# A change to a kernel

A Trainium2 kernel in Tile. Each change is traced through the code before it is run; then its result is given, and at the end why.

## The inputs

From the reference program:

~~~python
kernel_name = 'mk_hybrid_d2_jaxref_r8_6826d5'
~~~

The reference program's inputs, by name, type and shape:

~~~text
L0_attn_a_x: float32 [4, 1024, 128]
L0_attn_a_w_att_val: float32 [16, 8, 8]
L0_attn_a_wv_w: float32 [128, 128]
L0_attn_a_wv_b: float32 [128]
L0_attn_a_out_w: float32 [128, 128]
L0_attn_a_out_b: float32 [128]
L0_attn_b_norm1_w: float32 [128]
L0_attn_b_norm2_w: float32 [128]
L0_attn_b_g_wq: float32 [128, 128]
L0_attn_b_g_kv_down: float32 [128, 32]
L0_attn_b_g_k_up: float32 [32, 32]
L0_attn_b_g_v_up: float32 [32, 32]
L0_attn_b_g_wo: float32 [128, 128]
L0_attn_b_l_wq: float32 [128, 128]
L0_attn_b_l_wk: float32 [128, 32]
L0_attn_b_l_wv: float32 [128, 32]
L0_attn_b_l_wo: float32 [128, 128]
L0_ffn_W1: float32 [128, 512]
L0_ffn_b1: float32 [512]
L0_ffn_W2: float32 [512, 128]
L0_ffn_b2: float32 [128]
L1_attn_a_Wq: float32 [128, 128]
L1_attn_a_bq: float32 [128]
L1_attn_a_Wk: float32 [128, 16]
L1_attn_a_bk: float32 [16]
L1_attn_a_Wv: float32 [128, 16]
L1_attn_a_bv: float32 [16]
L1_attn_a_Wo: float32 [128, 128]
L1_attn_a_bo: float32 [128]
L1_attn_b_Wq: float32 [128, 128]
L1_attn_b_Wk: float32 [128, 64]
L1_attn_b_Wv: float32 [128, 64]
L1_attn_b_Wo: float32 [128, 128]
L1_attn_b_head_scales: float32 [8]
L1_attn_b_head_dirs: float32 [8, 3]
L1_ffn_gate_w: float32 [8, 128]
L1_ffn_rms_w: float32 [128]
L1_ffn_W1: float32 [8, 352, 128]
L1_ffn_W2: float32 [8, 352, 128]
L1_ffn_W3: float32 [8, 128, 352]
~~~

## The kernel

This version passes the check below. Parts that the changes do not touch are left out, as marked.

~~~python
import math
from contextlib import ExitStack
import numpy as np
import concourse.bass as bass
import concourse.tile as tile
from concourse import mybir
from concourse.bass import IndirectOffsetOnAxis, ds
from concourse.masks import make_identity
F32 = mybir.dt.float32
FR = mybir.dt.float32r
BF = mybir.dt.bfloat16
I32 = mybir.dt.int32
AF = mybir.ActivationFunctionType
ALU = mybir.AluOpType
AX = mybir.AxisListType
PSUM = bass.MemoryType.PSUM
DRAM = bass.MemoryType.DRAM
B = 4
T = 1024
E = 128
H = 512
NT = 8
NH = 4
LN_EPS = 1e-5
RMS_EPS = 1e-6
RSQRT_MAGIC = float(0x5F3759DF)
NEG = -1.0e30
RS8 = 1.0 / math.sqrt(8.0)
DMIN = 1e-28
class Builder:
    def __init__(self, nc, tc, ctx, aps, nb, exact):
        self.nc, self.tc, self.aps, self.nb, self.exact = nc, tc, aps, nb, exact
        self.n = 0
        self.lane = "M"
        pool = lambda name, bufs, **k: ctx.enter_context(tc.tile_pool(name=name + ("x" if exact else ""), bufs=bufs, **k))
        self.base = pool("base", 1)
        self.sm = pool("sm", 2)
        self.mem = pool("mem", 1)
        self.dram = pool("dram", 1, space=DRAM)
        self.psum = pool("psum", 1, space=PSUM)
        self.rings = {"s": "012", "o": "3", "sl": "4", "ol": "5", "mP": "6", "mE": "7"}
        self.ringn = dict.fromkeys(self.rings, 0)
        self.ident = self.base.tile([128, 128], F32, name="ident")
        make_identity(nc, self.ident)
        self.zero = self.base.tile([128, 1], F32, name="zero")
        nc.vector.memset(self.zero, 0.0)
        one = self.t("E.R", [1, 128], FR)
        nc.vector.tensor_scalar(one, self.zero[0:1].broadcast_to([1, 128]), 1.0, None, ALU.add)
        self.one = self.dt([1, T], "one")
        self.dma(self.one.rearrange("p (o n) -> p o n", n=128), one.rearrange("p (o n) -> p o n", o=1).broadcast_to([1, T // 128, 128]))
        if not exact:
            self.ok = self.base.tile([128, 128], F32, name="ok")
            nc.gpsimd.memset(self.ok, 1.0)
        self.x = self.base.tile([128, nb, NT, E], F32, name="xres")
        for b in range(nb):
            for h in range(2):
                self.dma(self.xh(b, h), aps["x"][b, H * h : H * h + H].rearrange("(t p) e -> p t e", p=128))
        self.st, self.wst, self.bst, self.xo = {}, {}, {}, {}
        self.kpn = self.qsn = self.en = 0
    def nm(self, s):
        self.n += 1
        return f"{s}_{self.n}"
    def t(self, tag, shape, dt=F32):
        return self.mem.tile(shape, dt, tag=tag, name=self.nm(tag.replace(".", "")))
    def s(self, tag, shape, dt=F32):
        tag = tag + self.lane
        return self.sm.tile(shape, dt, tag=tag, name=self.nm(tag))
    def dt(self, shape, name):
        n = self.nm("d" + name)
        return self.dram.tile(shape, F32, tag=n, name=n)
    def bank(self, ring, shape=(128, 512)):
        r = self.rings[ring]
        tag = "b" + r[self.ringn[ring] % len(r)]
        self.ringn[ring] += 1
        return self.psum.tile(list(shape), F32, tag=tag, name=self.nm(tag))
    def dma(self, out, in_):
        fix = lambda a: a.bitcast(F32) if a.dtype == FR else a
        self.nc.sync.dma_start(fix(out), fix(in_))
    def load(self, name, tag=None):
        ap = self.aps[name]
        t = self.t(tag or "c." + name, list(ap.shape))
        self.dma(t, ap)
        return t
    def bcast(self, name, tag=None):
        ap = self.aps[name]
        n = ap.shape[0]
        t = self.t(tag or "c." + name, [128, n])
        self.dma(t, ap.rearrange("(o n) -> o n", o=1).broadcast_to([128, n]))
        return t
    def split(self, name, tags, tmp):
        t = self.load(name, tmp)
        hi, lo = (self.t(x, list(t.shape), FR) for x in tags)
        self.nc.vector.tensor_copy(hi, t)
        self.nc.vector.tensor_tensor(lo, t, hi.bitcast(F32), ALU.subtract)
        return hi, lo
    def clear(self, x, eng=None):
        (eng or self.nc.vector).tensor_copy(x, self.zero[0 : x.shape[0]].broadcast_to(list(x.shape)))
    def rsqrt(self, v, n, scale, eps, tag, pool=True):
# ... lines 99 to 104 left out
        eng.tensor_scalar(hv, ve, -0.5, None, ALU.mult)
        eng.tensor_scalar(y.bitcast(I32), ve.bitcast(I32), -0.5, RSQRT_MAGIC, ALU.mult, ALU.add)
        for _ in range(3):
            eng.tensor_tensor(a, y, y, ALU.mult)
# ... lines 109 to 115 left out
    def stats(self, x):
        nc = self.nc
        st = self.s("bnst", [128, NH, 6])
        mv = self.s("bnmv", [128, NH, 2])
        for t in range(NH):
            nc.vector.bn_stats(st[:, t], x[:, t])
        for t in range(NH):
            nc.vector.bn_aggr(mv[:, t], st[:, t])
        return mv
    def layernorm(self, x, y):
        nc = self.nc
        mv = self.stats(x)
        rstd = self.rsqrt(mv[:, :, 1], NH, 1.0, LN_EPS, "ln")
        for t in range(NH):
            nc.vector.tensor_scalar(y[:, t], x[:, t], mv[:, t, 0:1], rstd[:, t : t + 1], ALU.subtract, ALU.mult)
        return mv, rstd
    def rms_scaled(self, y, ms, u):
        r = self.rsqrt(ms, NH, 1.0, RMS_EPS, "ln")
        for t in range(NH):
            self.nc.vector.tensor_scalar(u[:, t], y[:, t], r[:, t : t + 1], None, ALU.mult)
    def ms_of_ln(self, mv, rstd):
        eng = self.nc.gpsimd
        ms = self.s("ms", [128, NH])
        eng.tensor_tensor(ms, rstd, rstd, ALU.mult)
        eng.tensor_tensor(ms, ms, mv[:, :, 1], ALU.mult)
        return ms
    def xh(self, b, h):
        return self.x[:, b, 4 * h : 4 * h + 4]
    def add_bias(self, b, h, bias):
        x = self.xh(b, h)
        self.nc.gpsimd.tensor_tensor(x, x, bias.rearrange("p (o e) -> p o e", o=1).broadcast_to([128, NH, E]), ALU.add)
    def transpose4(self, y, lo=0, n=128, ring="mP"):
        p = self.bank(ring)
        for i in range(4):
            self.nc.tensor.transpose(p[0:n, 128 * i : 128 * i + 128], y[:, i, lo : lo + n], self.ident)
        return p
    def split_psum(self, p, n, tags, pad=None, act=True):
        nc = self.nc
        w = H if pad is None else H + sum(pad)
        o = 0 if pad is None else pad[0]
        if len(tags) == 2:
            hi, lo = self.t(tags[0], [n, w], FR), self.t(tags[1], [n, w], FR)
        else:
            hl = self.t(tags[0], [64 + n, w], FR)
            hi, lo = hl[0:n], hl[64 : 64 + n]
        if pad is not None:
            for x in (hi, lo):
                for a, z in ((0, pad[0]), (o + H, w)):
# ... lines 164 to 171 left out
    def mm3(self, out, wh, wl, xh, xl):
        mm = self.nc.tensor.matmul
        mm(out, wh, xh, start=True, stop=False)
        mm(out, wl, xh, start=False, stop=False)
        mm(out, wh, xl, start=False, stop=True)
    def out_proj(self, b, h, oF, w, ring="mE"):
        p = self.bank(ring, (128, 4, 128))
        for i in range(4):
            self.nc.tensor.matmul(p[:, i], oF[:, 128 * i : 128 * i + 128], w, start=True, stop=True)
        x = self.xh(b, h)
        self.nc.vector.tensor_tensor(x, p, x, ALU.add)
    def scratch(self, parts, nh, hd, name, w, d=None, at=0):
        if d is None:
            d = self.dt([nh, len(parts), hd, w], name)
        for i, x in enumerate(parts):
            self.dma(d[:, i, :, at : at + x.shape[1]], x)
        return d
    def ffn_setup(self):
        self.w1 = self.split("ffn_w1", ("F.w1h", "F.w1l"), "E.y")
        self.b1 = self.load("ffn_b1")
        self.w2 = self.load("ffn_w2", "F.w2")
        self.b2 = self.bcast("ffn_b2")
    def ffn(self, b, h, act):
# ... lines 195 to 201 left out
        for q in range(2):
            s = slice(256 * q, 256 * q + 256)
            hT = self.t("E.hT", [128, 4, 256])
            for c2 in range(2):
# ... lines 206 to 210 left out
                for i in range(2):
# ... lines 212 to 214 left out
                    else:
                        nc.vector.tensor_scalar(hT[:, c], p[:, i], self.b1[:, c : c + 1], 0.0, ALU.add, ALU.max)
                yield 1.5
            p = self.bank("mE", (128, 2, 128))
# ... lines 219 to 224 left out
    def wide_setup(self):
        self.kp = []
        for i in range(3):
            a, b = self.t(f"K{i}a", [128, 3, T], FR), self.t(f"K{i}b", [128, T], FR)
            self.kp.append([a[:, 0], a[:, 1], a[:, 2], b])
        a, b = self.t("Qa", [128, 3, T], FR), self.t("Qb", [128, T], FR)
        self.qs = [[a[:, 0], a[:, 1]], [a[:, 2], b]]
        self.qa = a
# ... lines 233 to 244 left out
    def load_q(self, d, p, dm=None):
# ... lines 246 to 248 left out
        src = d.rearrange("(s p c) i d n -> p (c i d) s n", s=2, p=2)[p]
        sh = None if dm is None else dm.rearrange("(s p c) n -> p c s n", s=2, p=2)[p]
        if i == 0:
            self.dma(self.qa[0:96, 0:2], src)
            if sh is not None:
                self.dma(self.qa[96:100, 0:2], sh)
        else:
            for s in range(2):
                self.dma(q[s][0:96], src[:, s])
                if sh is not None:
                    self.dma(q[s][96:100], sh[:, s])
        return q
    def load_k(self, d, n=3):
        k = self.kp[self.kpn % n]
        self.kpn += 1
        for c in range(4):
            self.dma(k[c][24 * c : 24 * c + 24], d[c].rearrange("i d n -> (i d) n"))
        return k
    def absq(self, st, h, q, tag):
        a = self.t(tag, [128, H], FR)
        self.nc.vector.scalar_tensor_tensor(a, q, -1.0, q, ALU.mult, ALU.max)
        st["aq", h] = a
    def absmax(self, st, h, k, n):
        nc = self.nc
        if h == 0:
            st["km"] = self.s(f"km{n}", [n, 4])
        nc.vector.tensor_reduce(st["km"][:, 2 * h : 2 * h + 1], k, AX.X, ALU.max)
        nc.vector.tensor_reduce(st["km"][:, 2 * h + 1 : 2 * h + 2], k, AX.X, ALU.min)
        if h == 1:
            km, kn = self.s(f"ka{n}", [n, 1]), self.s(f"kb{n}", [n, 4])
            nc.vector.scalar_tensor_tensor(kn, st["km"], -1.0, st["km"], ALU.mult, ALU.max)
            nc.vector.tensor_reduce(km, kn, AX.X, ALU.max)
            return km
    def bound(self, st, km, tag):
        nc = self.nc
        A = self.s("A", [128, 16], FR)
        n = self.bones.shape[1]
        A = A[:, 0:n]
        nc.vector.tensor_scalar(A, self.bones, km, None, ALU.mult)
        st["dm"] = self.dt([n, T], "dm")
        for h in range(2):
            p = self.bank("mP")
            nc.tensor.matmul(p[0:n], A, st["aq", h], start=True, stop=True)
            m = self.t(tag, [n, H], FR)
            nc.vector.tensor_scalar(m, p[0:n], -1.0, None, ALU.mult)
            self.dma(st["dm"][:, H * h : H * h + H], m)
    def wide_max(self, st):
        nc = self.nc
        mx = self.t("M.oU", [128, 16, NT])
        for p in range(2):
            q = self.load_q(st["dq"], p)
            for s in range(2):
                g = 2 * s + p
                k = self.load_k(st["dk"][4 * g : 4 * g + 4])
                for c in range(4):
                    for t in range(NT):
                        m2 = self.s("m2", [128, 2])
                        for i in range(2):
                            ps = self.bank("s")
                            nc.tensor.matmul(ps, q[s][0:96, 128 * t : 128 * t + 128], k[c][0:96, H * i : H * i + H], start=True, stop=True)
                            nc.vector.tensor_reduce(m2[:, i : i + 1], ps, AX.X, ALU.max)
                        nc.vector.tensor_tensor(mx[:, 4 * g + c, t : t + 1], m2[:, 0:1], m2[:, 1:2], ALU.max)
        pt = self.bank("o", (128, 128))
        nc.tensor.transpose(pt, mx.rearrange("p h t -> p (h t)"), self.ident)
        m = self.t("M.nmx", [128, 128], FR)
        nc.vector.tensor_scalar(m, pt, -1.0, None, ALU.mult)
        st["dm"] = self.dt([16, T], "dm")
        self.dma(st["dm"].rearrange("h (t q) -> (h t) q", q=128), m)
    def wide(self, st, kof, qof, vof, causal, KR):
        nc = self.nc
        d = st["do"] = self.dt([8, 2, 2, 8, T], "do")
        for p in range(2):
            oU = self.t("M.oU", [128, T])
            kk = [kof(2 * s + p) for s in range(2)]
            qq = qof(p)
            for half in range(2):
                po = self.bank("o")
                ktiles = range(4 * half + 4) if causal else range(NT)
                units = [(s, j, c) for s in range(2) for j in ktiles for c in range(4)]
                es = {}
                offs = lambda j: max(0, 128 * (j - 4 * half)) if causal else 0
                def pv(s, j):
                    off = offs(j)
                    for c in range(4):
                        nc.tensor.matmul(
                            po[32 * c : 32 * c + 32, off:], vof(s, p, c, j), es.pop((s, j, c))[:, off:],
                            start=(s, j) == (0, 0), stop=(s, j) == (1, ktiles[-1]),
                            tile_position=(0, 32 * c), skip_group_check=True,
                        )
                for n, (s, j, c) in enumerate(units):
                    off = offs(j)
                    qoff = min(off, 256)
                    ps = self.bank("s")
                    nc.tensor.matmul(
                        ps[:, qoff:], kk[s][c][0:KR, 128 * j : 128 * j + 128],
                        qq[s][0:KR, 512 * half + qoff : 512 * half + 512], start=True, stop=True,
                    )
                    e = self.er[self.en % len(self.er)]
                    self.en += 1
                    nc.scalar.activation(e[:, off:], ps[:, off:], AF.Exp, scale=RS8)
                    if causal and j >= 4 * half:
                        blk = e[:, off : off + 128]
                        nc.gpsimd.affine_select(out=blk, in_=blk, pattern=[[1, 128]], compare_op=ALU.is_ge, fill=0.0, base=0, channel_multiplier=-1)
                    es[(s, j, c)] = e
                    if n % 4 == 3 and n >= 7:
                        pv(*units[n - 4][:2])
                    if n % 4 == 3:
                        yield 2.1 * (512 - off * 0.7) / 512
                pv(*units[-1][:2])
                nc.vector.tensor_copy(oU[:, 512 * half : 512 * half + 512], po)
            self.dma(d[:, :, p].rearrange("a b x n -> (a b) x n"), oU)
    def wide_epi(self, st, b, wo, check):
        nc = self.nc
        d = st["do"]
        D = self.t("E.D", [128, 128])
        R = self.t("E.R", [128, 128])
        oG = self.t("E.oG", [128, T])
        Rb = self.t("E.Rb", [128, T])
        dr = self.dt([16, T], "dr")
        for p in range(2):
            self.dma(D[64 * p : 64 * p + 64], d[:, 1, p, 0].rearrange("cs (q n) -> cs q n", q=8))
        self.dma(oG, d[:, 0].rearrange("cs p x n -> cs (p x) n"))
        yield 5
        if check:
            self.range_check(D, R)
        nc.vector.reciprocal(R, D)
        for p in range(2):
            self.dma(dr.rearrange("(cs p) (q n) -> p cs q n", p=2, q=8)[p], R[64 * p : 64 * p + 64])
        yield 4
        self.dma(Rb, dr.rearrange("a (o n) -> a o n", o=1).broadcast_to([16, 8, T]))
        yield 5
        for h in range(2):
            s = slice(H * h, H * h + H)
            nc.vector.tensor_tensor(oG[:, s], oG[:, s], Rb[:, s], ALU.mult)
            self.out_proj(b, h, oG[:, s], wo)
            yield 2
    def range_check(self, D, g):
        n = D.shape[0]
        self.nc.gpsimd.tensor_scalar(g, D, DMIN, None, ALU.is_ge)
        self.nc.gpsimd.tensor_tensor(self.ok[0:n], self.ok[0:n], g, ALU.mult)
    def a_setup(self):
        nc = self.nc
        self.aaw = self.split("aa_w", ("AC.0", "AC.1"), "P.y")
        self.aa_wv = self.load("aa_wv", "AC.2")
        self.aa_bv = self.bcast("aa_bv", "AC.3")
        self.aa_wo = self.load("aa_wo", "AC.4")
        self.aa_bo = self.bcast("aa_bo", "AC.5")
        self.bones = self.load("c_bones", "c.bones")
        va = [self.t(x, [128, n, 8, 48]) for x, n in (("Va", NT), ("Vb", 6), ("Vc", 2))]
        for x in va:
            nc.gpsimd.memset(x, 0.0)
            for i in (8, 40):
                nc.vector.memset(x[:, :, :, i : i + 1], 1.0)
        self.va = lambda b, j: va[0][:, j] if b % 2 == 0 else va[1][:, j] if j < 6 else va[2][:, j - 6]
    def a_ring(self):
        t = self.t("L16", [128, 8, 512])
        self.er = [t[:, i] for i in range(8)]
    def a_pro(self, b, h):
        nc = self.nc
        y = self.t("P.y", [128, NH, E])
        self.layernorm(self.xh(b, h), y)
        self.add_bias(b, h, self.aa_bo)
        yield 4
        p = self.transpose4(y)
        kh = self.t("P.y", [128, H], FR)
        kl = self.t("P.lo", [128, H], FR)
        yT = self.t("P.uT", [128, H])
        nc.vector.tensor_copy(yT, p)
        nc.scalar.copy(kh, yT)
        nc.gpsimd.tensor_tensor(kl, yT, kh.bitcast(F32), ALU.subtract)
        yield 3
        pq = self.bank("mP")
        self.mm3(pq, *self.aaw, kh, kl)
        qh, ql = self.split_psum(pq, 128, ("P.u", "P.r1"), act=False)
        yield 3
        st = self.st.setdefault(b, {})
        st["dq"] = self.scratch((qh, qh, ql), 16, 8, "dq", T, st.get("dq"), H * h)
        st["dk"] = self.scratch((kh, kl, kh), 16, 8, "dk", T, st.get("dk"), H * h)
        pv = self.bank("mP", (128, 4, 128))
        for i in range(4):
            nc.tensor.matmul(pv[:, i], yT[:, 128 * i : 128 * i + 128], self.aa_wv, start=True, stop=True)
        bv = self.aa_bv.rearrange("p (s qc d) -> p s qc d", s=2, qc=8)
# ... lines 431 to 435 left out
        yield 3
        if not self.exact:
            self.absq(st, h, qh.bitcast(F32), ("P.qkv", "P.k")[h])
            km = self.absmax(st, h, yT, 128)
# ... lines 440 to 443 left out
    def a_main(self, b):
        st = self.st[b]
        if self.exact:
            self.wide_max(st)
        vof = lambda s, p, c, j: self.va(b, j)[:, 4 * p + c, 16 * s : 16 * s + 32]
        yield from self.wide(
            st, lambda g: self.load_k(st["dk"][4 * g : 4 * g + 4]), lambda p: self.load_q(st["dq"], p, st["dm"]), vof, False, 100
        )
    def a_epi(self, b):
        return self.wide_epi(self.st[b], b, self.aa_wo, not self.exact)
    def fold(self, w, scale):
        self.nc.vector.tensor_scalar(w, w, scale, None, ALU.mult)
    def g_setup(self):
        nc = self.nc
        self.gw = self.t("c.gw", [128, 256])[:, 0:192]
        self.dma(self.gw[:, 0:128], self.aps["ab_gwq"])
        dn = self.load("ab_down", "P.y")
        up = self.load("ab_up", "P.uT")
        p = self.bank("mP", (128, 64))
        nc.tensor.matmul(p, dn, up, start=True, stop=True)
        nc.vector.tensor_copy(self.gw[:, 128:192], p)
# ... lines 465 to 476 left out
    def g_ring(self):
        a, b = self.t("K1a", [128, 6, 512]), self.t("K1b", [128, 2, 512])
        self.er = [a[:, i] for i in range(6)] + [b[:, i] for i in range(2)]
    def qkv_rope(self, u, w, rope, h):
# ... lines 481 to 485 left out
        for t2 in range(2):
            p = self.bank("mP", (128, 2, 192))
            for i in range(2):
                t = 2 * t2 + i
# ... lines 490 to 502 left out
        ss = self.s("ss", [128, NH * 20])
        nc.vector.tensor_reduce(ss, sq.rearrange("p t (h d) -> p (t h) d", d=8), AX.X, ALU.add)
        yield 3
        rs = self.rsqrt(ss, NH * 20, 1.0 / 8, RMS_EPS, "qn", False)
# ... lines 507 to 534 left out
    def g_main(self, b):
        st = self.st[b]
        k = self.load_k(st["dk"], 1)
        vof = lambda s, p, c, j: self.vg[:, b % 2, j, c, 16 * s : 16 * s + 32]
        yield from self.wide(st, lambda g: k, lambda p: self.load_q(st["dq"], p), vof, True, 96)
    def g_epi(self, b):
        return self.wide_epi(self.st[b], b, self.gwo, False)
# ... lines 542 to 565 left out
    def win_setup(self):
        nc = self.nc
        fr = self.t("Vb", [128, 2048], FR)
        self.wq = [fr[:, 1024 * i : 1024 * i + 1024].rearrange("p (g q) -> p g q", g=4) for i in range(2)]
        fr = self.t("Va", [128, 3072], FR)
        self.wk = {}
        f32 = self.t("L16", [128, 4096])
# ... lines 573 to 578 left out
        for q in self.wq:
            self.clear(q[64:128].rearrange("p g q -> p (g q)"))
            nc.vector.tensor_copy(
                q[0:64].rearrange("p g (m q) -> p (g m) q", q=64),
                self.ident[0:64, 0:64].rearrange("p (o q) -> p o q", o=1).broadcast_to([64, 16, 64]),
            )
        for i, (n, mask) in enumerate((("l", "c_maskl"), ("a", "c_maska"))):
            k = fr[:, 1536 * i : 1536 * i + 1536].rearrange("p (c m k) -> p c m k", c=4, m=4)
            self.wk[n] = k
            m = self.t("L.m", [64, 96])
            self.dma(m, self.aps[mask])
            self.clear(k[64:128].rearrange("p c m k -> p (c m k)"))
            nc.vector.tensor_copy(
# ... lines 592 to 597 left out
            nc.vector.memset(wv, 0.0)
            nc.vector.memset(wv[:, 0:2, :, 8:9], 1.0)
            nc.vector.memset(wv[:, 2:4, :, 24:25], 1.0)
        self.vT = self.t("vT", [64, T + 32])
        nc.vector.memset(self.vT[0:32, 0:32], 0.0)
        for a in (0, T + 16):
            nc.vector.memset(self.vT[32:48, a : a + 16], 0.0)
    def win_v(self, st, h, p, r, n, bias):
        nc = self.nc
        o = self.vT[r : r + n, st["back"] + H * h : st["back"] + H * h + H]
        if bias is None:
            nc.vector.tensor_copy(o, p[0:n])
        else:
            nc.vector.tensor_scalar(o, p[r : r + n], bias, None, ALU.add)
    def win_scratch(self, st, h, qh, ql, kh, kl, nk):
        st["dq"] = self.scratch((qh, qh, ql), 16, 8, "dqw", T, st.get("dq"), H * h)
        st["dk"] = self.scratch((kh, kl, kh), nk, 8, "dkw", T + 32, st.get("dk"), 0 if h == 0 else st["back"] + H)
    def win_max(self, st, wk):
        nc = self.nc
        wq = self.wq
        mx = self.s("mxw", [64, 4, 4, 4])
        for pr in range(2):
            for g in range(4):
                for m in range(4):
                    ps = self.bank("sl", (128, 2, 96))
                    nc.tensor.matmul(ps[0:64], wq[pr][0:112, g, 64 * m : 64 * m + 64], wk[0:112, 2 * pr : 2 * pr + 2, m], start=True, stop=True)
                    nc.vector.tensor_reduce(mx[:, 2 * pr : 2 * pr + 2, g, m], ps[0:64], AX.X, ALU.max)
        pt = self.bank("sl", (64, 64))
        nc.tensor.transpose(pt, mx.rearrange("p c g m -> p (c g m)"), self.ident[0:64, 0:64])
        nm = self.s("nmw", [64, 64], FR)
        nc.vector.tensor_scalar(nm, pt, -1.0, None, ALU.mult)
        d = self.dt([64, 64], "dmw")
        self.dma(d, nm)
        for pr in range(2):
            self.dma(wq[pr][112:114], d.rearrange("(pr c g m) q -> pr c g (m q)", pr=2, c=2, g=4)[pr])
    def win_epi(self, b, half, wo, check):
        nc = self.nc
        D = self.t("L.D", [64, 128])
        R = self.t("L.R", [64, 128])
        oUf = self.oUw.rearrange("p g q n -> p (g q n)")
        self.dma(D, oUf.rearrange("(a x) n -> a x n", x=16)[:, 8])
        if check:
            self.range_check(D, R)
        nc.vector.reciprocal(R, D)
        dr = self.dt([8, 1024], "drw")
        self.dma(dr.rearrange("a (q n) -> (a q) n", q=8), R)
        self.dma(self.Rbw, dr.rearrange("a (o n) -> a o n", o=1).broadcast_to([8, 16, 1024]))
        yield 0
        nc.vector.tensor_tensor(oUf, oUf, self.Rbw, ALU.mult)
        d = self.dt([2, 2, 4, 8, 1024], "dow")
        for c in range(4):
            self.dma(d[:, :, c].rearrange("s x d n -> (s x) d n"), oUf[32 * c : 32 * c + 32])
        yield 0
        for s in range(2):
            self.dma(
                self.oFw.rearrange("p (q s n) -> p s q n", q=2, s=2)[:, s],
                d[s, 0].rearrange("c d (g q n) -> (c d g) q n", g=4, q=2),
            )
        self.out_proj(b, half, self.oFw, wo)
    def win_main(self, b, kind, scale, wo, edge, shift):
        nc = self.nc
        st = self.wst[kind, b]
        nk = st["dk"].shape[0]
        wq, wk = self.wq, self.wk[kind]
        WR = 114 if shift else 112
        r, n = (0, 32) if kind == "l" else (32, 16)
        dq = st["dq"].rearrange("(g pr c) i d n -> pr (c i d) g n", g=4, pr=2)
        dm = st["dm"].rearrange("(g pr c) n -> pr c g n", g=4, pr=2) if shift and not self.exact else None
        def load(qt, pr):
            self.dma(wq[pr][64:112], dq[pr][:, :, 256 * qt : 256 * qt + 256])
            for c in (2 * pr, 2 * pr + 1):
                src = st["dk"][c * nk // 4].rearrange("i d n -> (i d) n")
                win = bass.AP(src.tensor, src.offset + 256 * qt, [list(src.ap[0]), [64, 4], [1, 96]])
                self.dma(wk[64 + 24 * (c % 2) : 88 + 24 * (c % 2), c], win)
            if dm is not None:
                self.dma(wq[pr][112:114], dm[pr][:, :, 256 * qt : 256 * qt + 256])
        def values(qt):
            wv = self.wv[self.wvn % 2]
            self.wvn += 1
            pv = self.bank("sl", (128, 4, n))
            for m in range(4):
                o = 256 * qt + 64 * m
                nc.tensor.transpose(pv[0:96, m], self.vT[r : r + n, o : o + 96], self.ident[r : r + n, r : r + n])
            for s in range(2):
                src = pv[0:96, 2 * s : 2 * s + 2].rearrange("p m (j o d) -> p m j o d", o=1, d=8).broadcast_to([96, 2, nk, 4 // nk, 8])
# ... lines 683 to 686 left out
        def pv(po, wv, pr, mm, s, e):
            for i in range(2):
                c = 2 * pr + i
                nc.tensor.matmul(
                    po[32 * c : 32 * c + 32, 256 * mm : 256 * mm + 256], wv[:, 2 * s + mm, c, :], e[0:96, 256 * i : 256 * i + 256],
                    start=(mm, s) == (0, 0), stop=(mm, s) == (1, 1), tile_position=(0, 32 * c), skip_group_check=True,
                )
# ... lines 694 to 698 left out
        for qt in range(4):
            half, q2 = qt // 2, qt % 2
            if shift and self.exact:
                self.win_max(st, wk)
            po = self.bank("ol")
            late = None
            for pr in range(2):
                for mm in range(2):
                    for s in range(2):
# ... lines 708 to 717 left out
                        if edge and qt == 0 and m == 0:
                            nc.gpsimd.memset(e[0:32], 0.0)
                        if late is not None:
                            pv(po, wv, *late)
                        late = (pr, mm, s, e)
# ... lines 723 to 727 left out
            wv = nwv
            if epi is not None and q2 == 0:
                for _ in epi:
                    yield 1
# ... lines 732 to 735 left out
            if q2 == 1:
                epi = self.win_epi(b, half, wo, shift and not self.exact)
                next(epi)
                yield 1
# ... lines 740 to 742 left out
    def l_main(self, b):
        return self.win_main(b, "l", RS8, self.lwo, True, False)
    def la_setup(self):
        self.lawq = self.split("la_wq", ("AC.0", "AC.1"), "L.m")
        self.lawkv = self.split("la_wkv", ("AC.2", "AC.3"), "L.m")
        self.lawo = self.load("la_wo", "AC.4")
        self.labo = self.bcast("la_bo", "AC.5")
        self.labq = self.load("la_bq")
        self.labkv = self.load("la_bkv")
        self.laex = self.load("c_laex")
        if self.exact:
            return
        self.bones = self.load("c_bones", "c.bones")
    def la_pro(self, b, h):
# ... lines 757 to 763 left out
        yield 2
        p = self.bank("mP")
        self.mm3(p, *self.lawq, yh, yl)
        qh = self.t("P.u", [128, H], FR)
        ql = self.t("P.r1", [128, H], FR)
        nc.scalar.activation(qh, p, AF.Identity, bias=self.labq)
        nc.vector.scalar_tensor_tensor(ql, p, self.labq, qh.bitcast(F32), ALU.add, ALU.subtract)
        yield 2
        if not self.exact:
            self.absq(st, h, qh.bitcast(F32), ("P.qkv", "P.uT")[h])
        p = self.bank("mP")
        self.mm3(p[0:48], *self.lawkv, yh, yl)
        kk = self.t("P.k", [80, H + 16], FR)
        kh, kl = kk[0:16], kk[64:80]
        o = 16 if h == 0 else 0
# ... lines 779 to 784 left out
        self.win_scratch(st, h, qh, ql, kh, kl, 2)
        if not self.exact:
            km = self.absmax(st, h, kh[:, o : o + H].bitcast(F32), 16)
            if h == 1:
                pk = self.bank("mP", (128, 1))
                nc.tensor.matmul(pk, self.laex, km, start=True, stop=True)
                self.bound(st, pk, "P.y")
        yield 3
    def la_main(self, b):
        return self.win_main(b, "a", 1.0, self.lawo, False, True)
    def lb_setup(self):
# ... lines 796 to 803 left out
        nc.vector.tensor_tensor(self.hdirs, self.dirs, hs.rearrange("p (h o) -> p h o", o=1).broadcast_to([128, 8, 3]), ALU.mult)
        kb = self.t("Va", [128, 3072], FR)
        fr = self.t("Vb", [128, 2304], FR)
        ks = self.t("c.ks", [128, 32], FR)
        self.kb = [kb[:, 1536 * i : 1536 * i + 1536].rearrange("p (j k) -> p j k", j=4) for i in range(2)]
        self.qb = [fr[:, 1024 * i : 1024 * i + 1024].rearrange("p (a q) -> p a q", a=4) for i in range(2)]
# ... lines 810 to 835 left out
        self.identb = self.t("c.identb", [128, 128], BF)
        nc.vector.tensor_copy(self.identb, self.ident)
        mt = self.t("F.w1h", [128, 2, 256])
        self.dma(mt, self.aps["c_maskt"])
        r2 = lambda a: a.rearrange("p (o q) -> p o q", o=1).broadcast_to([128, 2, a.shape[1]])
        mk = self.t("F.w1l", [128, 2, 2, 256], BF)
# ... lines 842 to 848 left out
        mb = self.t("E.y", [128, 2, 256])
        self.dma(mb, self.aps["c_maskb"])
        self.mkq = [mk[:, 1 + i] for i in range(2)]
        for i in range(2):
# ... lines 853 to 857 left out
    def lb_pro(self, b, h):
# ... lines 859 to 866 left out
        for t2 in range(2):
            p = self.bank("mP", (128, 2, 256))
            for i in range(2):
                t = 2 * t2 + i
# ... lines 871 to 887 left out
        nc.gpsimd.tensor_tensor(t3, q[:, :, :, 0:3], bh(self.dirs), ALU.mult)
        nc.vector.tensor_reduce(qd, t3.rearrange("p t h d -> p (t h) d"), AX.X, ALU.add)
        nc.gpsimd.tensor_tensor(
            t3, bh(self.hdirs), qd.rearrange("p (t h o) -> p t h o", h=8, o=1).broadcast_to([128, NH, 8, 3]), ALU.mult
# ... lines 892 to 903 left out
        if h == 0:
            vs, ks, kk = self.vsink[b % 2], self.ks[b % 2], self.ksink[b % 2]
            p = self.bank("mP", (128, 64))
            nc.tensor.matmul(p[0:32], self.sinksel, qkv[:, 0, 192:256], start=True, stop=True)
            pj = p[0:32].rearrange("p (j o d) -> p j o d", o=1, d=16).broadcast_to([32, 4, 2, 16])
# ... lines 909 to 919 left out
    def lb_quarter(self, b, qt):
# ... lines 921 to 923 left out
        self.dma(q[0:96], st["dq"].rearrange("(a jj) i d n -> (jj i d) a n", jj=2)[:, :, 256 * qt : 256 * qt + 256])
        lo = max(0, 256 * qt - 128)
        n = 256 * qt + 256 - lo
        for j in range(4):
# ... lines 928 to 930 left out
        for ti in range(2):
# ... lines 932 to 935 left out
            for a in range(4):
# ... lines 937 to 939 left out
                nc.tensor.matmul(ps[:, :, 0:n], self.identb, mk, start=False, stop=True, skip_group_check=True)
                nc.vector.tensor_reduce(mx[:, a, :, ti], ps[:, :, 0:n], AX.X, ALU.max)
                yield 1.3
            if qt > 0:
# ... lines 944 to 946 left out
                ms = self.s("msb", [128, 8])
                nc.vector.tensor_reduce(ms, ps.rearrange("p a j s -> p (a j) s"), AX.X, ALU.max)
                nc.vector.tensor_tensor(mx[:, :, :, ti], mx[:, :, :, ti], ms.rearrange("p (a j) -> p a j", j=2), ALU.max)
        pt = self.bank("sl", (16, 128))
        nc.tensor.transpose(pt, mx.rearrange("p a j t -> p (a j t)"), self.ident)
        nm = self.t("L.R", [16, 128], FR)
        nc.vector.tensor_scalar(nm, pt, -1.0, None, ALU.mult)
        d = self.dt([16, 128], "dmb")
# ... lines 955 to 957 left out
    def lb_main(self, b, qt):
        nc = self.nc
        R = 98
# ... lines 961 to 1015 left out
    def lb_epi(self, b, h):
        nc = self.nc
        d = self.dt([4, 32, 2, H], "dob")
        D = self.t("L.D", [32, 128])
        R = self.t("L.R", [32, 128])
# ... lines 1021 to 1050 left out
    def moe_init(self, nbg):
# ... lines 1052 to 1055 left out
        for i in range(2):
            X = self.dt([n, 128, E], "Xs")
# ... lines 1058 to 1063 left out
    def late_rings(self):
        self.rings.update(s="01", sl="42")
# ... lines 1066 to 1116 left out
    def rv(self, name, *shape):
        n = int(np.prod(shape))
        names = " ".join("abc"[: len(shape)])
        return self.rt[name][:, 0:n].rearrange(f"p ({names}) -> p {names}", **dict(zip("abc", shape)))
    def moe_new(self, key, bs):
        n = NT * len(bs)
        self.mst[key] = {"bs": tuple(bs), "N": n, "M": 2 * n + 7, "i": len(self.mst) % 2}
# ... lines 1124 to 1145 left out
    def moe_route(self, st):
        nc = self.nc
        N = st["N"]
# ... lines 1149 to 1152 left out
        for a in range(0, N, 8):
            l = lg[:, a : a + 8]
            n = l.shape[1]
            A = l.rearrange("p t (o e) -> p t o e", o=1).broadcast_to([128, n, 8, 8])
# ... lines 1157 to 1162 left out
            nc.gpsimd.tensor_tensor(g1, g1, g2, ALU.add)
            nc.vector.tensor_reduce(rank[:, a : a + 8], g1, AX.X, ALU.add)
        o1, o2, t8 = (self.rv(x, N, 8) for x in ("o1", "o2", "t8"))
        both_ = mk("both", [128, N, 8], BF)
# ... lines 1167 to 1169 left out
        l1, l2 = mk("l1", [128, N]), mk("l2", [128, N])
        nc.vector.tensor_reduce(l1, lg, AX.X, ALU.max)
        nc.gpsimd.tensor_tensor(t8, lg, o2, ALU.mult)
        nc.vector.tensor_reduce(l2, t8, AX.X, ALU.add)
        w1, w2 = mk("w1" + gi, [128, N]), mk("w2" + gi, [128, N])
        nc.vector.tensor_tensor(w2, l2, l1, ALU.subtract)
# ... lines 1176 to 1180 left out
        bo = both_.rearrange("p t e -> p (t e)")
        p1 = self.bank("mP", (128, N * 8))
        nc.tensor.matmul(p1, self.below, bo, start=True, stop=True)
        pos = self.rv("pos", N, 8)
        nc.vector.tensor_copy(pos, p1.rearrange("p (t e) -> p t e", e=8))
        p2 = self.bank("mP", (128, N * 8))
        nc.tensor.matmul(p2, self.allone, bo, start=True, stop=True)
        cum = [self.rv("cum0", N + 1, 8), self.rv("cum1", N + 1, 8)]
# ... lines 1189 to 1196 left out
        cum = cum[a]
        ti = mk("ti", [128, 8], I32)
        nc.vector.tensor_scalar(ti, cum[:, N], 127.0, None, ALU.add)
        nc.vector.tensor_scalar(ti, ti, 7, None, ALU.arith_shift_right)
# ... lines 1201 to 1203 left out
        for k in (1, 2, 4):
            nc.vector.tensor_copy(e1[:, 0 : k + 1], e0[:, 0 : k + 1])
            nc.vector.tensor_tensor(e1[:, k + 1 : 9], e0[:, k + 1 : 9], e0[:, 1 : 9 - k], ALU.add)
            e0, e1 = e1, e0
        base = mk("bs", [128, 8])
        nc.vector.tensor_scalar(base, e0[:, 0:8], 128.0, None, ALU.mult)
        nc.vector.tensor_tensor(pos, pos, cum[:, 0:N], ALU.add)
        nc.vector.tensor_tensor(pos, pos, base.rearrange("p (o e) -> p o e", o=1).broadcast_to([128, N, 8]), ALU.add)
        st["idx"] = []
        for i, o in enumerate((o1, o2)):
            nc.vector.tensor_tensor(t8, pos, o, ALU.mult)
            f = mk("fidx", [128, N])
            nc.vector.tensor_reduce(f, t8, AX.X, ALU.add)
            ii = mk(f"idx{i}{gi}", [128, N], I32)
            nc.vector.tensor_copy(ii, f)
            st["idx"].append(ii)
        st["w"] = (w1, w2)
        M = st["M"]
        ge = self.rt["ge"][:, 0 : 8 * M].rearrange("p (m e) -> p m e", e=8)
        nc.vector.tensor_tensor(
            ge, self.slot[:, 0:M].rearrange("p (m o) -> p m o", o=1).broadcast_to([1, M, 8]),
            e0[0:1, 1:9].rearrange("p (o e) -> p o e", o=1).broadcast_to([1, M, 8]), ALU.is_ge,
        )
        ef = mk("ef", [1, M])
        nc.vector.tensor_reduce(ef, ge, AX.X, ALU.add)
        ei = mk("ei" + gi, [1, M], I32)
        nc.vector.tensor_scalar(ei, ef, 7.0, None, ALU.min)
        st["ei"] = ei
        yield 6
    def moe_scatter(self, st):
        nc = self.nc
        X = self.Xs[self.mn % 2]
# ... lines 1236 to 1248 left out
    def moe_tiles(self, st):
        nc = self.nc
        M = st["M"]
        st["O"] = self.dt([M, 128, E], "Os")
        reg, xs, hs = {}, {}, {}
        def s1(i):
            reg[i] = nc.tensor.value_load(st["ei"][0:1, i : i + 1], min_val=0, max_val=7)
            xt = self.mxt[i % 3]
            self.dma(xt, st["X"][i])
            p = self.bank("o", (128, 128))
            nc.tensor.transpose(p, xt, self.ident)
            xh, xl = self.mx[i % 2]
            nc.scalar.copy(xh, p)
            nc.vector.tensor_tensor(xl, p, xh.bitcast(F32), ALU.subtract)
            xs[i] = xh, xl
# ... lines 1264 to 1276 left out
        def s3(i):
            p = self.bank("o", (128, 3, 128))
            for c in range(3):
                nc.tensor.transpose(p[:, c], self.hm[i % 3][:, 128 * c : 128 * c + 128], self.ident)
            hs[i] = self.mhT[i % 2]
            nc.scalar.copy(hs[i], p)
        def s4(i):
            hT = hs.pop(i)
            r = reg.pop(i)
            p = self.bank("mE", (128, 128))
            for c in range(3):
                nc.tensor.matmul(p, hT[:, c], self.mw3[:, c, ds(r, 1), :].rearrange("p o n -> p (o n)"), start=c == 0, stop=c == 2)
            o = self.mot[i % 2]
            nc.vector.tensor_copy(o, p)
            self.dma(st["O"][i], o)
# ... lines 1292 to 1313 left out
    def store(self, b, h):
        self.dma(self.aps["out"][b, H * h : H * h + H].rearrange("(t p) e -> p t e", p=128), self.xh(b, h))
class Plan:
    def __init__(self, S):
        self.S = S
        self.tasks = {}
    def add(self, name, lane, deps, gen):
        self.tasks[name] = (lane, [d for d in deps if d in self.tasks], gen)
    def run(self):
        done, lanes, pending = {}, {}, dict(self.tasks)
        clock = {l: 0.0 for l, _, _ in self.tasks.values()}
        cur = dict.fromkeys(clock)
        while pending or any(cur.values()):
            best = None
            for l in clock:
                if cur[l]:
                    c = (clock[l], l, None)
                else:
                    c = None
                    for name, (tl, deps, _) in pending.items():
                        if tl == l and all(d in done for d in deps):
                            s = max([clock[l]] + [done[d] for d in deps])
                            if c is None or s < c[0] - 1e-6:
                                c = (s, l, name)
                if c and (best is None or c[0] < best[0]):
                    best = c
            t, l, name = best
            if name is not None:
                cur[l] = (name, self.tasks[name][2]())
                del pending[name]
                clock[l] = t
            name, g = cur[l]
            self.S.lane = l
            try:
                clock[l] += next(g)
            except StopIteration:
                done[name] = clock[l]
                cur[l] = None
def both(f, b, *k):
    for h in range(2):
        yield from f(b, h, *k)
def once(f):
    def g():
        r = f()
        if r is not None:
            yield from r
        yield 1
    return g
def network(S, nb, blocks):
    P = Plan(S)
    R = range(nb)
    x = {b: [] for b in R}
    have = set()
    groups = [list(R)[i : i + 2] for i in range(0, nb, 2)]
    if "moe" in blocks:
        P.add("moe_init", "S", [], once(lambda: S.moe_init(min(2, nb))))
    mains = []
    vals = []
    lanes_l = []
    ffns = []
    if "attn_a" in blocks or "attn_b" in blocks:
        P.add("wide_setup", "M", [], once(S.wide_setup))
    prev_scatter = []
    for i, blk in enumerate(blocks):
        k = str(i)
        last = i == len(blocks) - 1
        if blk == "attn_a":
            P.add("a_setup", "P", [], once(S.a_setup))
# ... lines 1382 to 1389 left out
        elif blk == "ffn":
            if "ffn" not in have:
                P.add("ffn_setup", "E", [], once(S.ffn_setup))
            for b in R:
# ... lines 1394 to 1412 left out
        elif blk == "l1a":
            if "win" not in have:
                P.add("win_setup", "L", [], once(S.win_setup))
            ep = [f"a_epi{b}" for b in R] + [f"a_pro{b}" for b in R]
# ... lines 1417 to 1423 left out
        elif blk == "moe":
            if "moe" not in have:
                P.add("late_rings", "M", ["moe_init"] + mains, once(S.late_rings))
                P.add("moe_setup", "S", ["moe_init"] + mains + [f"l_pro{b}" for b in R], once(S.moe_setup))
# ... lines 1428 to 1451 left out
        have.add(blk)
    if blocks[-1] != "moe":
        for b in R:
            P.add(f"store{b}", "E", x[b], once(lambda b=b: [S.store(b, h) for h in range(2)] and None))
    P.run()
def rope_tables(base, hd, inter):
    inv = (1.0 / np.float32(base) ** (np.arange(0, hd, 2, dtype=np.float32) / np.float32(hd))).astype(np.float32)
    f = (np.arange(T, dtype=np.float32)[:, None] * inv[None, :]).astype(np.float32)
    c, s = np.cos(f).astype(np.float32), np.sin(f).astype(np.float32)
    if inter:
        c2 = np.repeat(c, 2, axis=1)
        s2 = np.stack([-s, s], axis=-1).reshape(T, hd)
    else:
        c2 = np.concatenate([c, c], axis=1)
        s2 = np.concatenate([-s, s], axis=1)
    tm = lambda a: np.ascontiguousarray(a.reshape(NT, 128, hd).transpose(1, 0, 2))
    return tm(c2), tm(s2)
def constants():
# ... lines 1470 to 1487 left out
    k = np.arange(256)[None, :] - 128
    ok = (k <= q) & (q - k <= 127)
    a["c_maskb"] = np.where(np.stack([ok | (k < -124), ok], axis=1), np.float32(0), neg)
    r, c = np.arange(128)[:, None], np.arange(256)[None, :]
    wm = lambda first: np.where((c >= r) & ((c - r <= 127) | (first & (r < 4))), np.float32(0), neg)
# ... lines 1493 to 1516 left out
    w3[:, 0:352] = f("L1_ffn_W3").transpose(0, 2, 1)
    hb = lambda x: x.reshape((2, 2, 2) + x.shape[1:]).swapaxes(1, 2).reshape(x.shape)
    a = {
        "x": f("L0_attn_a_x"),
        "aa_w": blk,
        "aa_wv": f("L0_attn_a_wv_w").T,
        "aa_bv": f("L0_attn_a_wv_b"),
        "aa_wo": f("L0_attn_a_out_w").T.reshape(2, 2, 4, 8, 128).transpose(2, 0, 1, 3, 4).reshape(128, 128),
        "aa_bo": f("L0_attn_a_out_b"),
        "ffn_w1": f("L0_ffn_W1"),
        "ffn_b1": f("L0_ffn_b1").reshape(4, 128).T,
        "ffn_w2": f("L0_ffn_W2").reshape(4, 128, 128).transpose(1, 0, 2),
        "ffn_b2": f("L0_ffn_b2"),
        "ab_n1": f("L0_attn_b_norm1_w").reshape(128, 1),
        "ab_n2": f("L0_attn_b_norm2_w").reshape(128, 1),
        "ab_gwq": gcd(f("L0_attn_b_g_wq")),
        "ab_down": f("L0_attn_b_g_kv_down").T,
        "ab_up": np.concatenate([f("L0_attn_b_g_k_up"), f("L0_attn_b_g_v_up")], axis=1),
        "ab_gwo": f("L0_attn_b_g_wo"),
        "ab_lw": np.concatenate([gcd(f("L0_attn_b_l_wq")), f("L0_attn_b_l_wk"), f("L0_attn_b_l_wv")], axis=1),
        "ab_lwo": f("L0_attn_b_l_wo").reshape(4, 4, 8, 128).transpose(0, 2, 1, 3).reshape(128, 128),
        "la_wq": gcd(f("L1_attn_a_Wq")),
        "la_wkv": kv,
        "la_bq": gcd(f("L1_attn_a_bq")).reshape(128, 1),
        "la_bkv": bkv,
        "la_wo": f("L1_attn_a_Wo").reshape(4, 4, 8, 128).transpose(0, 2, 1, 3).reshape(128, 128),
        "la_bo": f("L1_attn_a_bo"),
        "lb_w": np.concatenate([hb(f("L1_attn_b_Wq").T.reshape(8, 16, 128)).reshape(128, 128).T, f("L1_attn_b_Wk"), f("L1_attn_b_Wv")], axis=1),
        "lb_wo": f("L1_attn_b_Wo"),
        "lb_dirs": hb(f("L1_attn_b_head_dirs")).reshape(24),
        "lb_hs": hb(f("L1_attn_b_head_scales")),
        "mo_gate": f("L1_ffn_gate_w").T,
        "mo_rms": f("L1_ffn_rms_w").reshape(128, 1),
        "mo_w1": f("L1_ffn_W1").transpose(2, 0, 1),
        "mo_w2": f("L1_ffn_W2").transpose(2, 0, 1),
        "mo_w3": w3.reshape(8, 3, 128, 128).transpose(2, 1, 0, 3),
    }
    a.update(constants())
    return {k: np.ascontiguousarray(v) for k, v in a.items()}
def program(nc, aps, nb, blocks, exact=False):
    with tile.TileContext(nc) as tc:
        with ExitStack() as ctx:
            network(Builder(nc, tc, ctx, aps, nb, exact), nb, blocks)
def kernel(**inputs):
    import concourse.bacc as bacc
    from concourse.bass_utils import run_bass_kernel_spmd
    arrays = layout(inputs)
    nc = bacc.Bacc("TRN2", target_bir_lowering=False, num_devices=1)
    aps = {}
    for name, a in arrays.items():
        aps[name] = nc.dram_tensor(f"in_{name}", a.shape, mybir.dt.from_np(a.dtype), kind="ExternalInput").ap()
    aps["out"] = nc.dram_tensor("out_0", (B, T, E), F32, kind="ExternalOutput").ap()
    program(nc, aps, B, ["attn_a", "ffn", "attn_b", "ffn", "l1a", "moe", "l1b", "moe"])
    r = run_bass_kernel_spmd(nc, [{f"in_{k}": v for k, v in arrays.items()}], core_ids=[0])
    return r.results[0]["out_0"]
~~~

## The check

Each version is built for the chip and then run in the instruction-level simulator with its race detector on. The run must end, and the outputs must be finite and agree with the reference within bounds. A version can fail by a data race, a semaphore race, a deadlock, NaN or inf, wrong values, a read of memory that it has not written, or a refusal by the build. The simulator fills memory that was never written with NaN and refuses most reads of bytes that still belong to an earlier tile. Tile gives a tile its slot at its first write; tiles of one tag take their slots in the order in which the code first writes them, while other ready work may be reordered; a deadlock over slots is found when the kernel is built.

## Change 1, to the kernel above

~~~diff
--- before.py
+++ after.py
@@ -49,7 +49,7 @@
         self.one = self.dt([1, T], "one")
         self.dma(self.one.rearrange("p (o n) -> p o n", n=128), one.rearrange("p (o n) -> p o n", o=1).broadcast_to([1, T // 128, 128]))
         if not exact:
-            self.ok = self.base.tile([128, 128], F32, name="ok")
+            self.ok = self.base.tile([128, 1], F32, name="ok")
             nc.gpsimd.memset(self.ok, 1.0)
         self.x = self.base.tile([128, nb, NT, E], F32, name="xres")
         for b in range(nb):
@@ -370,7 +370,7 @@
         self.dma(oG, d[:, 0].rearrange("cs p x n -> cs (p x) n"))
         yield 5
         if check:
-            self.range_check(D, R)
+            self.range_check(D)
         nc.vector.reciprocal(R, D)
         for p in range(2):
             self.dma(dr.rearrange("(cs p) (q n) -> p cs q n", p=2, q=8)[p], R[64 * p : 64 * p + 64])
@@ -382,10 +382,20 @@
             nc.vector.tensor_tensor(oG[:, s], oG[:, s], Rb[:, s], ALU.mult)
             self.out_proj(b, h, oG[:, s], wo)
             yield 2
-    def range_check(self, D, g):
+    def range_check(self, D):
         n = D.shape[0]
-        self.nc.gpsimd.tensor_scalar(g, D, DMIN, None, ALU.is_ge)
-        self.nc.gpsimd.tensor_tensor(self.ok[0:n], self.ok[0:n], g, ALU.mult)
+        m = self.s("okm", [128, 1])
+        self.nc.vector.tensor_scalar(D, D, DMIN / 4, None, ALU.max)
+        self.nc.vector.tensor_reduce(m[0:n], D, AX.X, ALU.min)
+        self.nc.gpsimd.tensor_tensor(self.ok[0:n], self.ok[0:n], m[0:n], ALU.min)
+    def beyond(self):
+        nc = self.nc
+        p = self.bank("mP", (1, 128))
+        nc.tensor.transpose(p, self.ok, self.ident)
+        f, i = self.s("okf", [1, 1]), self.s("oki", [1, 1], I32)
+        nc.vector.tensor_reduce(f, p, AX.X, ALU.min)
+        nc.vector.tensor_scalar(i, f, DMIN, None, ALU.is_lt)
+        return nc.values_load(i, min_val=0, max_val=1)
     def a_setup(self):
         nc = self.nc
         self.aaw = self.split("aa_w", ("AC.0", "AC.1"), "P.y")
@@ -637,7 +647,7 @@
         oUf = self.oUw.rearrange("p g q n -> p (g q n)")
         self.dma(D, oUf.rearrange("(a x) n -> a x n", x=16)[:, 8])
         if check:
-            self.range_check(D, R)
+            self.range_check(D)
         nc.vector.reciprocal(R, D)
         dr = self.dt([8, 1024], "drw")
         self.dma(dr.rearrange("a (q n) -> (a q) n", q=8), R)
@@ -1556,7 +1566,13 @@
 def program(nc, aps, nb, blocks, exact=False):
     with tile.TileContext(nc) as tc:
         with ExitStack() as ctx:
-            network(Builder(nc, tc, ctx, aps, nb, exact), nb, blocks)
+            S = Builder(nc, tc, ctx, aps, nb, exact)
+            network(S, nb, blocks)
+            again = None if exact else S.beyond()
+        if again is not None:
+            with tc.If(again > 0):
+                with ExitStack() as ctx:
+                    network(Builder(nc, tc, ctx, aps, nb, True), nb, blocks)
 def kernel(**inputs):
     import concourse.bacc as bacc
     from concourse.bass_utils import run_bass_kernel_spmd
~~~

### Trace

**Step 1. The hunks.**
- `self.ok` in pool `base` shrinks from [128, 128] to [128, 1] F32; the gpsimd memset to 1.0 stays.
- `wide_epi` calls `self.range_check(D)`, so `R` (tag `E.R`) loses its gpsimd write.
- `range_check` clamps `D` in place on vector, min-reduces it into `m` (pool `sm`, tag `okm` plus lane), and folds `m` into `self.ok` on gpsimd.
- `beyond` is new: a bank from ring `mP` (tag `b6`) of (1, 128), tags `okf` and `oki`, and a register load.
- `win_epi` makes the same call change, with `D` and `R` at [64, 128].
- `program` keeps the Builder, calls `beyond` inside the first `ExitStack`, then traces a second Builder with `exact=True` under `tc.If(again > 0)`.

**Step 2. Who writes `ok` before it is read?** `nc.gpsimd.memset(self.ok, 1.0)` fills all 128 partitions when `not exact`. `range_check` reads `self.ok[0:n]`: n = 128 from `wide_epi`, 64 from `win_epi`. Both lie inside the tile. `beyond` runs only when `exact` is false, so the tile exists. Every byte the transpose reads is covered by the memset.

**Step 3. `range_check` by hand.** For batch 0, attn_a, `D` is [128, 128], filled by the two DMAs `D[64 * p : 64 * p + 64]`, p = 0 and 1. The vector instruction writes `D` at the same addresses it reads, so there is no shifted overlap; the same elements come in and go out. `DMIN / 4` is 2.5e-29, a normal fp32 number. `m` is [128, 1], and `tensor_reduce(m[0:n], D, AX.X, ALU.min)` reduces 128 columns to one. Free-axis reduction is the legal direction on VectorE. For the window, n = 64: `m[0:64]` is written and `m[0:64]` is read, so rows 64..127 of that slot, never written, are never read.

**Step 4. Does the clamp change results?** Denominators above 2.5e-29 pass through unchanged into `reciprocal(R, D)`. Smaller ones give a reciprocal of at most 4e28, finite, and also leave `ok` below `DMIN`, which selects the second network. A healthy denominator sees no difference.

**Step 5. Does `R` lose an ordering it needed?** Formerly gpsimd wrote `g` into `R` and `reciprocal` overwrote it. Now the reciprocal is the first write. It writes all of `R`, [128, 128] or [64, 128], before the DMA to `dr` or `drw` reads it. The DMA depends on the reciprocal through the tile, so the removed write carried no data anyone needed.

**Step 6. Can lanes E and L collide on `ok` or `okm`?** `s` appends `self.lane`, so the scratch tags are separate, two slots each. `ok` is read and written only on gpsimd during the network, each instruction on partitions 0..n-1 of one column. Core k serves its own 16 partitions in every one, so no core reads another's output. The minimum is order-independent. The gpsimd operands are all SBUF, as the Trainium skill's GPSIMD page requires.

**Step 7. `beyond`, operand shapes.** `transpose(p, self.ok, self.ident)` has in = [128, 1], identity [128, 128], out [1, 128]: in.T @ identity gives 1 by 128. Output is F32 as is the input; 512 bytes fit one 2 KiB bank. An fp32 transpose is outside the 2-byte pair rule on the PSUM page. `late_rings` updates only `s` and `sl`, so `mP` still means bank tag `b6`, whose earlier tiles have all been traced. `tensor_reduce(f, p, AX.X, ALU.min)` reads 128 written columns of one partition, one PSUM input. `f` is [1, 1] F32; the next instruction writes 0 or 1 as I32 into `i`, in SBUF. Each name is written before its reader.

**Step 8. Is the flag's direction right?** `ok` starts at 1.0 and only falls. If all denominators are at least 1e-28, `f < DMIN` is 0, and `again > 0` is false. If any is below, the value is 1, inside `max_val=1`. `values_load` yields a value that `tc.If` compares, in the documented form of `If(rv < n)`. Its exact signature is not visible; the call resembles the `value_load` in `moe_tiles`.

**Step 9. Space.** `ok` falls by 508 bytes per partition before padding; the added `sm` tags are single-element tiles, two slots each. Growth is negligible or negative. The second Builder allocates after the first `ExitStack` has closed every pool, and pool names carry the suffix `x`. It has no `ok` and no `c.bones`, but adds `M.nmx` (512 bytes) and small `mxw`, `nmw`, `m2` tiles. Its total cannot be formed from the printed lines.

**Step 10. Does the exact branch trace?** `a_main` calls `wide_max`, which sets `st["dm"]` before `load_q(st["dq"], p, st["dm"])`. Its `mx` uses tag `M.oU`, one slot; it is read by the transpose before `wide` first writes its own `oU`, so the slot order is not circular. Indices: g = 2s + p runs 0, 2, then 1, 3; 4g + c covers 0..15, so all of `mx` is written. `win_max` writes `mx[:, 2 * pr : 2 * pr + 2, g, m]` for all pr, g, m: 64 columns, all covered, transposed against `ident[0:64, 0:64]`. `nm` goes to `d`, then rows 112:114. `range_check` is not called there, since `check` is `not self.exact`, so the missing `ok` is never named.

**Step 11. The untaken branch and `out`.** The second network reloads `x` into its own `xres` and stores `out` again. Tile tracks dependences and places the semaphores around the block; the stores are ordered by it. `moe_tiles` loads further registers inside the block, but pops them with `reg.pop(i)`. Omitted lines (a_pro, win_main, moe_* and others) may hold something specific to `exact`; nothing is concluded from them.

**Step 12. Weighing.** No fault has followed from the printed lines. The largest exposure is building the whole exact network inside `tc.If`, where space or a builder check could refuse it. The riskiest new access is the in-place clamp of `D` ahead of the reciprocal, closed by `tensor_scalar(D, D, DMIN / 4, None, ALU.max)` having identical input and output addresses and a tracked dependence to `reciprocal(R, D)`. The forecast is a pass, with a build refusal next.

Verdict before the run: it passes the check (chance of passing: 69 in 100).

### Result

The version was refused by the build.

~~~text
AssertionError: tensor_tensor on nc.gpsimd: min with in0 dt.float32, in1 dt.float32 and out dt.float32 has no Pool-engine datapath: with a floating-point out the Pool engine runs only pow, or add, subtract and mult on floating-point inputs (neuron-cc: NCC_IBIR766 "the Pool engine only supports pow/add/subtract/mult for float TensorTensor", or NCC_IXCG966 / NCC_IXCG083 when in0 is a 32- or 64-bit integer); use nc.vector.tensor_tensor
  line 1466, in network: P.run()
  line 1358, in run: clock[l] += next(g)
  line 373, in wide_epi: self.range_check(D)
  line 390, in range_check: self.nc.gpsimd.tensor_tensor(self.ok[0:n], self.ok[0:n], m[0:n], ALU.min)
~~~

## Trying a fix

The message refuses `tensor_tensor` on `nc.gpsimd` with `min` for float32 inputs and a float32 output: with a floating-point output the Pool engine runs only pow, or add, subtract and mult. The line is `self.nc.gpsimd.tensor_tensor(self.ok[0:n], self.ok[0:n], m[0:n], ALU.min)` in `range_check`, reached from `wide_epi`. The change set it off: the earlier version folded a 0/1 mask into `self.ok` with `ALU.mult`, which is allowed, and the change replaced that by `ALU.min`. `win_epi` reaches the same line, so one edit mends both callers. A repair can supply the minimum on an engine that has it. Vector already computes `m`, and both operands are SBUF tiles starting at partition 0, so `nc.vector.tensor_tensor` keeps the running minimum that `beyond` compares with `DMIN`. No other printed gpsimd `tensor_tensor` uses `min`.

~~~diff
--- before.py
+++ after.py
@@ -388,5 +388,5 @@
         self.nc.vector.tensor_scalar(D, D, DMIN / 4, None, ALU.max)
         self.nc.vector.tensor_reduce(m[0:n], D, AX.X, ALU.min)
-        self.nc.gpsimd.tensor_tensor(self.ok[0:n], self.ok[0:n], m[0:n], ALU.min)
+        self.nc.vector.tensor_tensor(self.ok[0:n], self.ok[0:n], m[0:n], ALU.min)
     def beyond(self):
         nc = self.nc
~~~

The minimum moves to the engine that the message names, with the same operands, both starting at partition 0, and no added tile or byte. The refusal came in the first `wide_epi`, so everything later is still unbuilt: the transpose of a [128, 1] tile, the call `nc.values_load`, whose signature is not printed, and the whole exact network under `tc.If`, with its space and its registers. Those hidden places carry most of the risk. Chance of passing: 66 in 100.

The patched version was refused by the build.

~~~text
ValueError: Not enough space for pool "memx" with 186.03125 kb per partition, max_allocated=0 in MemoryType.SB. There was 185.625 kb per partition left
  Pool allocated at kernel.py:35
  line 1585, in kernel: program(nc, aps, B, ["attn_a", "ffn", "attn_b", "ffn", "l1a", "moe", "l1b", "moe"])
  line 1574, in program: with ExitStack() as ctx:
~~~

### A second try, on top of the first

The first fault is gone: the Pool `min` is no longer refused, and a fault that it hid now shows. Pool `memx`, whose suffix `x` marks the exact Builder that the change traces under `tc.If`, needs 186.03125 kb per partition where 185.625 kb are left. It is short by 0.40625 kb, which is 416 bytes. `wide_max` runs only when `exact` holds, and there `m = self.t("M.nmx", [128, 128], FR)` takes a slot of 512 bytes of its own. A repair has to free at least 416 bytes without dropping the second network. `mx` in the same function uses tag `M.oU`, whose slot `wide` already sizes at [128, T], 4096 bytes. `m` is computed from `pt`, after the transpose has finished with `mx`, and before `wide` writes `oU`, so that slot can carry it. This suits better than cutting a tag that both networks use.

~~~diff
--- before.py
+++ after.py
@@ -311,5 +311,5 @@
         pt = self.bank("o", (128, 128))
         nc.tensor.transpose(pt, mx.rearrange("p h t -> p (h t)"), self.ident)
-        m = self.t("M.nmx", [128, 128], FR)
+        m = self.t("M.oU", [128, 128], FR)
         nc.vector.tensor_scalar(m, pt, -1.0, None, ALU.mult)
         st["dm"] = self.dt([16, T], "dm")
~~~

Dropping 512 bytes brings `memx` to 185.53125 kb, 96 bytes below what is left, provided that no left-out line uses `M.nmx`. The first writes in `M.oU` run `mx`, `m`, `oU`, and each waits only for earlier readers: the transpose, then the DMA to `dm`. No cycle forms. The remaining risk is a further refusal in the exact network, such as one over registers inside `tc.If`, or a fault in the run. Chance of passing: 77 in 100.

The patched version passed the check.

The pass confirms both hunks together: the build accepts vector's minimum, and the exact network fits its pools. It tested no hunk alone, ran nothing on a chip, and need not have taken the branch. For the check the patch cures both faults. It gives up only the Pool placement of the fold. The saving assumed that no left-out line uses `M.nmx`. `a_setup` still loads `c_bones` in the exact network, where no printed line uses it.

## Why change 1 failed

Two rules decide. The first comes from the builder: the Pool engine's `tensor_tensor` takes a short list of operations on floats, and a minimum is not on it. Before the change the fold was a multiply, which is. It depends on the operation and dtypes alone, so no shape, slot or schedule avoids the refusal.

The second is that a pool must fit in the SBUF left when it is placed. A tag keeps its own slots, sized for its largest tile, whether or not its tile is alive at the same time as the others. Before the change `kernel` built no exact network, so `wide_max` and its extra slot never entered the total. Sharing `M.oU` adds nothing, because the three tiles follow one another and the largest already sets the slot.

On a chip. The build refuses this version, so no program exists and nothing reaches a chip.

The trace in hindsight. Step 6 missed the first fault. It met the failing line and closed with "The gpsimd operands are all SBUF", which checks memory only. That Pool runs a float `min` in `tensor_tensor` was assumed. The diff shows the operation changing from `ALU.mult` to `ALU.min` on an unchanged engine, and the printed gpsimd `tensor_tensor` calls of the passing kernel use only add, subtract and mult. That contrast was the warning; the refusal itself needed the builder's rule.

Step 9 came close to the second fault. It named `M.nmx` as 512 bytes, which is right, but left the exact network's total unformed, and the pool proved 416 bytes too large. It also says that the second Builder has no `c.bones`, yet `a_setup` runs `self.bones = self.load("c_bones", "c.bones")` with no test of `self.exact`; only `la_setup` returns before its load.

Step 12 gave a build refusal as the runner-up and named space in the exact network, which the second run bore out. The refusal that came first was of another kind. Step 10's reading of `M.oU` holds in the patched version, with `m` now between `mx` and `oU`.

To carry over. When a change gives a gpsimd `tensor_tensor` a new ALU operation, check the operation and dtypes against what the Pool engine runs, as well as where the operands live: per the message, a float output allows only pow, or add, subtract and mult on float inputs. When it also builds a second network, treat a space total that cannot be formed as an open risk, and look for tags whose tiles could share a slot.
